# A change to a kernel

A Trainium2 kernel in raw Bass. Each change is traced through the code before it is run; then its result is given, and at the end why.

## The inputs

From the reference program:

~~~python
kernel_name = 'mk_cond_resid_d2_seqx_r8_15dd5c'
~~~

The reference program's inputs, by name, type and shape:

~~~text
x: float32 [128, 32, 512]
itok_B_0_2: int32 [128]
itok_B_78_3631: int32 [128]
L0_cond_W: float32 [512, 512]
L0_cond_lora_A: float32 [5, 512, 32]
L0_cond_lora_B_w: float32 [512, 32]
L1_cond_log_dt: float32 [32]
L1_cond_C: float32 [32, 64, 2]
L1_cond_log_A_real: float32 [32, 64]
L1_cond_A_imag: float32 [32, 64]
L1_cond_D: float32 [32]
~~~

## The kernel

This version passes the check below.

~~~python
from contextlib import ExitStack
import math
import concourse.bass as bass
from concourse import mybir
F32 = mybir.dt.float32
F32R = mybir.dt.float32r
BF16 = mybir.dt.bfloat16
I32 = mybir.dt.int32
ALU = mybir.AluOpType
ACT = mybir.ActivationFunctionType
P = 128
H = 32
L = 512
CH = L // P
NLAB = 5
RANK = 32
LOW = (NLAB - 1) * RANK
LORA_SCALING = 0.5
NST = 64
LB = 32
LA = L // LB
HG = P // LA
NG = H // HG
PADK = P + L
GH = 4
GROUPS = H // GH
HALF = L // 2
RAW, TR, XR, LEAD = 4, 5, 4, 3
WARM = 6
ACT_KGEN, DVE_KGEN, PE_KGEN = 2, 3, 4
BETWEEN = {}
ROUND = 1.5 * 2.0 ** 23
LN2_HI = 0.693145751953125
LN2_LO = 1.42860682030941723e-6
def conditioned_residual(nc, xt, idx, wt, a_lab, ab, b3, log_dt, ssm, d_skip, out):
    ctx = ExitStack()
    with ctx:
        def sb(name, shape, dt=F32):
            return ctx.enter_context(nc.sbuf_tensor(name, shape, dt))
        def ps(name, shape):
            return ctx.enter_context(nc.psum_tensor(name, shape, F32))
        def sem(name):
            return ctx.enter_context(nc.semaphore(name))
        x_all = sb("x_all", [P, H, L])
        x_hi = sb("x_hi", [P, 2 * GH, L], F32R)
        x_lo = sb("x_lo", [P, 2 * GH, L], F32R)
        xs_hi = sb("xs_hi", [P, XR, L], F32R)
        xs_lo = sb("xs_lo", [P, XR, L], F32R)
        w_raw = sb("w_raw", [P, CH, L])
        w_hi = sb("w_hi", [P, CH, L], F32R)
        w_lo = sb("w_lo", [P, CH, L], F32R)
        a_raw = sb("a_raw", [P, CH, NLAB, RANK])
        a_diff = sb("a_diff", [P, CH, LOW])
        a_hi = sb("a_hi", [P, CH, LOW], F32R)
        a_lo = sb("a_lo", [P, CH, LOW], F32R)
        ab_raw = sb("ab_raw", [RANK, 2, L])
        b_raw = sb("b_raw", [3 * RANK, L])
        b_stack = sb("b_stack", [3 * RANK, L], F32R)
        low_sel = sb("low_sel", [RANK, GH, P])
        low_stack = sb("low_stack", [3 * RANK, 2, L], F32R)
        warm = sb("warm", [P, L], BF16)
        ident = sb("ident", [P, P], BF16)
        ident2 = sb("ident2", [P, P], BF16)
        idx_i = sb("idx_i", [P, 2, P], I32)
        idx_f = sb("idx_f", [P, 2, P])
        lab_neg = sb("lab_neg", [P, P])
        lab_of = sb("lab_of", [P, 1])
        lab_mask = sb("lab_mask", [P, P], I32)
        l_iota = sb("l_iota", [P, CH])
        len_mask = sb("len_mask", [P, CH, P], I32)
        logs = sb("logs", [P, 2, H])
        prm = sb("prm", [P, 3, H])
        d_row = sb("d_row", [1, H])
        ex = sb("ex", [P, 2, H])
        e_k = sb("e_k", [P, 2, H])
        e_r = sb("e_r", [P, 2, H])
        e_p = sb("e_p", [P, 2, H])
        e_i = sb("e_i", [P, 2, H], I32)
        half_a = sb("half_a", [P, H])
        re_dta = sb("re_dta", [P, H])
        turns = sb("turns", [P, H])
        tmp = sb("tmp", [P, 12, H])
        recip = sb("recip", [P, H])
        ramp_b = sb("ramp_b", [P, LB])
        ramp_a = sb("ramp_a", [P, LA])
        shift = sb("shift", [P, 2])
        sign = sb("sign", [P, 1])
        NQ, NP = H * LB, H * LA
        k_d = sb("k_d", [1, H, LA])
        k_one = sb("k_one", [1, HG])
        k_sb = sb("k_sb", [P, NG, HG * LB])
        zeros = sb("zeros", [H, P])
        with ExitStack() as early:
            def sb_early(name, shape):
                return early.enter_context(nc.sbuf_tensor(name, shape, F32))
            phase = sb_early("phase", [P, NQ + 2 * NP + 2 * H])
            whole = sb_early("whole", [P, NQ + 2 * NP + 2 * H])
            mag = sb_early("mag", [P, NQ + NP])
        t_hi = sb("t_hi", [P, TR, L], F32R)
        t_lo = sb("t_lo", [P, TR, L], F32R)
        t_raw = w_raw
        k_pad = nc.dram_tensor("k_pad", (H, PADK), F32).ap()
        y_ps = ps("y_ps", [P, CH, L])
        low_ps = ps("low_ps", [P, 2, L])
        k_pst = ps("k_ps", [P, 2, L])
        k_ps = k_pst[:].rearrange("p b (g n) -> p (b g) n", n=HG * LB)
        y2_ps = [k_pst[:, 0, :], k_pst[:, 1, :]]
        fold_ps = [k_pst[:, 0, :], k_pst[:, 1, :], low_ps[:, 0, :], low_ps[:, 1, :]]
        x0_load = [sem(f"x0_load{c}") for c in range(CH)]
        x_load = [sem(f"x_load{g}") for g in range(1, GROUPS)]
        w_load = [sem(f"w_load{c}") for c in range(CH)]
        a_load = sem("a_load")
        ab_load = sem("ab_load")
        idx_load = sem("idx_load")
        prm_load = sem("prm_load")
        t_load = [sem(f"t_load{i}") for i in range(RAW)]
        k_stored = sem("k_stored")
        zeros_stored = sem("zeros_stored")
        out_stored = sem("out_stored")
        warm_zero = sem("warm_zero")
        consts = sem("consts")
        ident_zero = sem("ident_zero")
        b_load = sem("b_load")
        b_hi_done = sem("b_hi_done")
        b_lo_done = sem("b_lo_done")
        a_diffed = sem("a_diffed")
        a_hi_done = sem("a_hi_done")
        a_lo_done = sem("a_lo_done")
        folded = sem("folded")
        w_sum = sem("w_sum")
        w_hi_done = sem("w_hi_done")
        w_lo_done = sem("w_lo_done")
        dve_own = sem("dve_own")
        masks = sem("masks")
        x_hi_done = sem("x_hi_done")
        x_lo_done = sem("x_lo_done")
        x_used = sem("x_used")
        low_done = sem("low_done")
        low_read = sem("low_read")
        lowst_hi = sem("lowst_hi")
        lowst_hi2 = sem("lowst_hi2")
        lowst_lo = sem("lowst_lo")
        y_done = sem("y_done")
        y_read = sem("y_read")
        pool_own = sem("pool_own")
        k_args = sem("k_args")
        k_funcs = sem("k_funcs")
        k_den = sem("k_den")
        k_recip = sem("k_recip")
        k_factors = sem("k_factors")
        k_product = sem("k_product")
        k_out = sem("k_out")
        xs_hi_done = sem("xs_hi_done")
        xs_lo_done = sem("xs_lo_done")
        t_hi_done = sem("t_hi_done")
        t_lo_done = sem("t_lo_done")
        y2_done = sem("y2_done")
        o_done = sem("o_done")
        block = ctx.enter_context(nc.Block())
        def f32(ap):
            return ap.bitcast(F32)
        def cols(c):
            return slice(c * P, (c + 1) * P)
        def heads_of(g):
            return slice(GH * g, GH * g + GH)
        def buf_of(g):
            return slice(GH * (g % 2), GH * (g % 2) + GH)
        def split_count(g):
            return CH + 2 * g
        def heads_between(g):
            at = sum(sum(BETWEEN[i]) for i in BETWEEN if i < g)
            a, b, c = BETWEEN.get(g, (0, 0, 0))
            return range(at, at + a), range(at + a, at + a + b), range(at + a + b, at + a + b + c)
        TAIL = sum(sum(n) for n in BETWEEN.values())
        LAST = H - 1
        @block.sync
        def _(sp):
            def load_x(g):
                sp.dma_start(x_all[:, heads_of(g), :], xt[:, heads_of(g), :]).then_inc(x_load[g - 1], 16)
            sp.dma_start(ab_raw[:], ab).then_inc(ab_load, 16)
            for c in range(CH):
                sp.dma_start(x_all[:, 0:GH, cols(c)], xt[:, 0:GH, cols(c)]).then_inc(x0_load[c], 16)
            for half in range(2):
                rows = slice(NST * half, NST * half + NST)
                sp.dma_start(logs[rows, 1, :], ssm[:, 0, :]).then_inc(prm_load, 16)
                sp.dma_start(prm[rows, :, :], ssm[:, 1:4, :]).then_inc(prm_load, 16)
            sp.dma_start(logs[:, 0, :], log_dt.rearrange("(o h) -> o h", o=1).broadcast_to([P, H]))\
                .then_inc(prm_load, 16)
            sp.dma_start(d_row[:], d_skip.rearrange("(o h) -> o h", o=1)).then_inc(prm_load, 16)
            sp.dma_start(b_raw[:], b3).then_inc(b_load, 16)
            load_x(1)
            sp.dma_start(idx_i[:], idx.rearrange("(o t) b -> o t b", o=1).broadcast_to([P, 2, P])).then_inc(idx_load, 16)
            for g in range(2, GROUPS):
                load_x(g)
            sp.wait_ge(consts, 3)
            sp.dma_start(k_pad[:, L:PADK], zeros[:]).then_inc(zeros_stored, 16)
            sp.wait_ge(k_out, 1)
            for j in range(HG):
                rows = k_pad[j:H:HG, 0:L].rearrange("g (a b) -> a g b", b=LB)
                sp.dma_start(rows, k_sb[LA * j:LA * j + LA, :, LB * j:LB * j + LB]).then_inc(k_stored, 16)
            sp.wait_ge(k_stored, 16 * HG)
            sp.wait_ge(zeros_stored, 16)
            def load_t(k):
                if k >= RAW:
                    sp.wait_ge(t_lo_done, k - RAW + 1)
                window = bass.AP(k_pad.tensor, k * PADK, [[1, P], [1, L]])
                sp.dma_start(t_raw[:, k % RAW, :], window).then_inc(t_load[k % RAW], 16)
            AHEAD = RAW + TR - 2
            for k in range(AHEAD):
                load_t(k)
            for h in range(LAST):
                if AHEAD + h < H:
                    load_t(AHEAD + h)
                sp.wait_ge(o_done, h + 1)
                sp.dma_start(out[:, h, :], x_all[:, h, :]).then_inc(out_stored, 16)
            sp.wait_ge(o_done, H)
            sp.dma_start(out[:, LAST, HALF:L], x_all[:, LAST, HALF:L]).then_inc(out_stored, 16)
            sp.wait_ge(o_done, H + 1)
            sp.dma_start(out[:, LAST, 0:HALF], x_all[:, LAST, 0:HALF]).then_inc(out_stored, 16)
            sp.wait_ge(out_stored, 16 * (H + 1))
        @block.gpsimd
        def _(pool):
            own = [0]
            def step(ins):
                own[0] += 1
                ins.then_inc(pool_own, 1)
                pool.wait_ge(pool_own, own[0])
            g = nc.gpsimd
            for i, (tile, one) in enumerate(((ident, 1.0), (ident2, 2.0))):
                g.memset(tile[:], 0.0).then_inc(ident_zero, 1)
                pool.wait_ge(ident_zero, i + 1)
                g.affine_select(out=tile[:], in_=tile[:], compare_op=ALU.not_equal, fill=one, base=0,
                                pattern=[[-1, P]], channel_multiplier=1).then_inc(consts, 1)
            g.memset(zeros[:], 0.0).then_inc(consts, 1)
            g.memset(low_sel[:], 0.0).then_inc(consts, 1)
            for q in range(NLAB - 1):
                step(g.memset(lab_of[q * RANK:(q + 1) * RANK, :], q + 1.0))
            g.iota(l_iota[:], pattern=[[P, CH]], base=0, channel_multiplier=1,
                   allow_small_or_imprecise_dtypes=True).then_inc(consts, 1)
            step(g.iota(ramp_b[:], pattern=[[-1, LB]], base=LB - 1, channel_multiplier=0,
                        allow_small_or_imprecise_dtypes=True))
            step(g.iota(ramp_a[:], pattern=[[-LB, LA]], base=LB * (LA - 1), channel_multiplier=0,
                        allow_small_or_imprecise_dtypes=True))
            step(g.memset(shift[:], 0.0))
            step(g.memset(shift[0:NST, 0:1], 0.25))
            step(g.memset(shift[NST:P, 1:2], 0.25))
            step(g.memset(sign[0:NST, :], 1.0))
            step(g.memset(sign[NST:P, :], -1.0))
            step(g.memset(k_d[:], 0.0))
            step(g.memset(k_one[:], 1.0))
            pool.wait_ge(prm_load, 16 * 6)
            def ts(o, i, s1, s2, op0, op1):
                step(g.tensor_scalar(o, i, s1, s2, op0, op1))
            def tt(o, a, b, op):
                step(g.tensor_tensor(o, a, b, op))
            ts(k_d[:, :, LA - 1], d_row[:], 1.0, 1.0, ALU.add, ALU.mult)
            ts(logs[:], logs[:], -87.0, 88.0, ALU.max, ALU.min)
            ts(e_k[:], logs[:], 1.0 / math.log(2.0), ROUND, ALU.mult, ALU.add)
            ts(e_k[:], e_k[:], 1.0, -ROUND, ALU.mult, ALU.add)
            ts(e_p[:], e_k[:], -LN2_HI, 0.0, ALU.mult, ALU.add)
            tt(e_r[:], logs[:], e_p[:], ALU.add)
            ts(e_p[:], e_k[:], -LN2_LO, 0.0, ALU.mult, ALU.add)
            tt(e_r[:], e_r[:], e_p[:], ALU.add)
            ts(e_p[:], e_r[:], 1.0 / math.factorial(7), 1.0 / math.factorial(6), ALU.mult, ALU.add)
            for n in range(5, -1, -1):
                tt(e_p[:], e_p[:], e_r[:], ALU.mult)
                ts(e_p[:], e_p[:], 1.0, 1.0 / math.factorial(n), ALU.mult, ALU.add)
            ts(e_i[:], e_k[:], 127.0, float(2 ** 23), ALU.add, ALU.mult)
            tt(ex[:], e_p[:], e_i[:].bitcast(F32), ALU.mult)
            dt, neg_re = ex[:, 0, :], ex[:, 1, :]
            a_im, c_re, c_im = prm[:, 0, :], prm[:, 1, :], prm[:, 2, :]
            tt(re_dta[:], dt, neg_re, ALU.mult)
            ts(re_dta[:], re_dta[:], -1.0, 0.0, ALU.mult, ALU.add)
            ts(half_a[:], re_dta[:], 0.5, 0.0, ALU.mult, ALU.add)
            tt(turns[:], a_im, dt, ALU.mult)
            ts(turns[:], turns[:], 1.0 / (2.0 * math.pi), 0.0, ALU.mult, ALU.add)
            def outer(o, v, ramp, n):
                tt(o.rearrange("p (h n) -> p h n", n=n), v.unsqueeze(2).to_broadcast([P, H, n]),
                   ramp.unsqueeze(1).to_broadcast([P, H, n]), ALU.mult)
            q_at, u_at, v_at, s_at = 0, NQ, NQ + NP, NQ + 2 * NP
            outer(phase[:, q_at:u_at], turns[:], ramp_b[:], LB)
            outer(phase[:, u_at:v_at], turns[:], ramp_a[:], LA)
            ts(phase[:, v_at:s_at], phase[:, u_at:v_at], shift[:, 1:2], 1.0, ALU.add, ALU.mult)
            ts(phase[:, q_at:v_at], phase[:, q_at:v_at], shift[:, 0:1], 1.0, ALU.add, ALU.mult)
            ts(phase[:, s_at:s_at + H], turns[:], 0.5, 0.0, ALU.mult, ALU.add)
            ts(phase[:, s_at + H:], turns[:], 1.0, 0.0, ALU.mult, ALU.add)
            ts(whole[:], phase[:], 1.0, ROUND, ALU.mult, ALU.add)
            ts(whole[:], whole[:], 1.0, -ROUND, ALU.mult, ALU.add)
            tt(phase[:], phase[:], whole[:], ALU.subtract)
            outer(mag[:, 0:NQ], re_dta[:], ramp_b[:], LB)
            outer(mag[:, NQ:NQ + NP], re_dta[:], ramp_a[:], LA)
            g.nop().then_inc(k_args, 1)
            pool.wait_ge(k_funcs, 3)
            tanh, sin_half, sin_one = half_a[:], phase[:, s_at:s_at + H], phase[:, s_at + H:]
            q = phase[:, q_at:u_at]
            u, v = phase[:, u_at:v_at], phase[:, v_at:s_at]
            T = [tmp[:, i, :] for i in range(12)]
            tt(T[0], neg_re, neg_re, ALU.mult)
            tt(T[1], a_im, a_im, ALU.mult)
            tt(T[0], T[0], T[1], ALU.add)
            ts(T[1], tanh, -1.0, 1.0, ALU.mult, ALU.add)
            own[0] += 1
            g.tensor_tensor(T[2], T[0], T[1], ALU.mult).then_inc(pool_own, 1)
            pool.wait_ge(pool_own, own[0])
            g.nop().then_inc(k_den, 1)
            ts(T[3], tanh, 1.0, 0.0, ALU.add, ALU.add)
            tt(T[4], sin_half, sin_half, ALU.mult)
            tt(T[4], T[4], T[3], ALU.mult)
            tt(T[4], tanh, T[4], ALU.subtract)
            ts(T[4], T[4], 2.0, 0.0, ALU.mult, ALU.add)
            tt(T[5], T[3], sin_one, ALU.mult)
            tt(T[6], T[5], a_im, ALU.mult)
            tt(T[7], T[4], neg_re, ALU.mult)
            tt(T[6], T[6], T[7], ALU.subtract)
            tt(T[7], T[5], neg_re, ALU.mult)
            tt(T[8], T[4], a_im, ALU.mult)
            tt(T[7], T[7], T[8], ALU.add)
            tt(T[8], c_re, T[6], ALU.mult)
            tt(T[9], c_im, T[7], ALU.mult)
            tt(T[9], T[8], T[9], ALU.add)
            tt(T[8], c_re, T[7], ALU.mult)
            tt(T[10], c_im, T[6], ALU.mult)
            tt(T[10], T[8], T[10], ALU.subtract)
            pool.wait_ge(k_recip, 1)
            ts(recip[:], recip[:], 2.0, 0.0, ALU.mult, ALU.add)
            tt(T[9], T[9], recip[:], ALU.mult)
            ts(T[9], T[9], sign[:], 1.0, ALU.mult, ALU.mult)
            tt(T[10], T[10], recip[:], ALU.mult)
            tt(q, q, mag[:, 0:NQ], ALU.mult)
            tt(u, u, mag[:, NQ:NQ + NP], ALU.mult)
            tt(v, v, mag[:, NQ:NQ + NP], ALU.mult)
            def by_head(o, i, c):
                tt(o.rearrange("p (h n) -> p h n", n=LA), i.rearrange("p (h n) -> p h n", n=LA),
                   c.unsqueeze(2).to_broadcast([P, H, LA]), ALU.mult)
            by_head(u, u, T[9])
            by_head(v, v, T[10])
            own[0] += 1
            g.tensor_tensor(u, u, v, ALU.add).then_inc(pool_own, 1)
            pool.wait_ge(pool_own, own[0])
            g.nop().then_inc(k_factors, 1)
            for k in range(H):
                pool.wait_ge(t_hi_done, k + 1)
                if k >= TR:
                    pool.wait_ge(y2_done, k - TR + 1)
                g.tensor_tensor(t_lo[:, k % TR, :], t_raw[:, k % RAW, ::-1], f32(t_hi[:, k % TR, :]),
                                ALU.subtract).then_inc(t_lo_done, 1)
        @block.scalar
        def _(act):
            s = nc.scalar
            def load_w(c):
                act.dma_start(w_raw[:, c, :], wt[cols(c), :]).then_inc(w_load[c], 16)
            def split_chunk_hi(c):
                act.wait_ge(x0_load[c], 16)
                s.copy(x_hi[:, 0:GH, cols(c)], x_all[:, 0:GH, cols(c)]).then_inc(x_hi_done, 1)
                act.wait_ge(w_sum, c + 1)
                s.copy(w_hi[:, c, :], w_raw[:, c, :]).then_inc(w_hi_done, 1)
            for c in range(CH):
                load_w(c)
            act.dma_start(a_raw[:], a_lab).then_inc(a_load, 16)
            for c in range(CH):
                split_chunk_hi(c)
            act.wait_ge(a_diffed, 1)
            s.copy(a_hi[:], a_diff[:]).then_inc(a_hi_done, 1)
            act.wait_ge(b_load, 16)
            s.mul(b_stack[:], b_raw[:], LORA_SCALING).then_inc(b_hi_done, 1)
            def split_x_hi(g, pair):
                act.wait_ge(x_load[g - 1], 16)
                if g >= 2:
                    act.wait_ge(x_used, g - 1)
                b, h = GH * (g % 2) + 2 * pair, GH * g + 2 * pair
                s.copy(x_hi[:, b:b + 2, :], x_all[:, h:h + 2, :]).then_inc(x_hi_done, 1)
            def stack_low(g):
                act.wait_ge(low_read, (NLAB - 1) * (g + 1))
                if g >= 2:
                    act.wait_ge(y_done, CH * (g - 1))
                sel = low_sel[:].rearrange("r h b -> r (h b)")
                s.copy(low_stack[0:RANK, g % 2, :], sel).then_inc(lowst_hi, 1)
                s.copy(low_stack[2 * RANK:3 * RANK, g % 2, :], sel).then_inc(lowst_hi2, 1)
            def evict(g, d):
                act.wait_ge(y_done, CH * g + d + 1)
                s.copy(x_all[:, heads_of(g), cols(d)], y_ps[:, d, :].rearrange("p (h b) -> p h b", b=P))\
                    .then_inc(y_read, 1)
            def split_xs_hi(h):
                act.wait_ge(y_read, CH * (h // GH + 1))
                if h >= XR:
                    act.wait_ge(y2_done, h - XR + 1)
                s.copy(xs_hi[:, h % XR, :], x_all[:, h, :]).then_inc(xs_hi_done, 1)
            def split_t_hi(k):
                act.wait_ge(t_load[k % RAW], 16 * (k // RAW + 1))
                if k >= TR:
                    act.wait_ge(y2_done, k - TR + 1)
                s.copy(t_hi[:, k % TR, :], t_raw[:, k % RAW, ::-1]).then_inc(t_hi_done, 1)
            def ahead(h):
                if h + LEAD < H:
                    split_t_hi(h + LEAD)
                    split_xs_hi(h + LEAD)
            first = min(BETWEEN, default=GROUPS - 1)
            for g in range(GROUPS):
                if g + 1 < GROUPS:
                    split_x_hi(g + 1, 0)
                    split_x_hi(g + 1, 1)
                if g == first:
                    for h in range(LEAD):
                        split_t_hi(h)
                        split_xs_hi(h)
                stack_low(g)
                if g == PE_KGEN:
                    act.wait_ge(k_product, 1)
                    s.copy(k_sb[:], k_ps).then_inc(k_out, 1)
                if g == ACT_KGEN:
                    act.wait_ge(k_args, 1)
                    s.activation(half_a[:], half_a[:], ACT.Tanh).then_inc(k_funcs, 1)
                    s.activation(mag[:], mag[:], ACT.Exp).then_inc(k_funcs, 1)
                after_1, after_2, after_3 = heads_between(g)
                evict(g, 0)
                evict(g, 1)
                if g == ACT_KGEN:
                    s.activation(phase[:], phase[:], ACT.Sin, scale=2.0 * math.pi).then_inc(k_funcs, 1)
                for h in after_1:
                    ahead(h)
                evict(g, 2)
                for h in after_2:
                    ahead(h)
                evict(g, 3)
                for h in after_3:
                    ahead(h)
            for h in range(TAIL, H):
                ahead(h)
        @block.tensor
        def _(pe):
            mm = nc.tensor.matmul
            pe.wait_ge(warm_zero, 1)
            for _ in range(WARM):
                mm(low_ps[:, 0, :], warm[:, 0:P], warm[:], start=True, stop=True)
            def fold(c):
                mm(fold_ps[c], ab_raw[:, 0, cols(c)], ab_raw[:, 1, :], start=True, stop=False, skip_group_check=True)
                mm(fold_ps[c][:, cols(c)], ident[:], ident2[:], start=False, stop=True,
                   skip_group_check=True).then_inc(folded, 1)
            pe.wait_ge(ab_load, 16)
            pe.wait_ge(consts, 2)
            fold(0)
            fold(1)
            def moving(t, g, c):
                return t[:, buf_of(g), cols(c)]
            def by_head(o):
                return o.rearrange("p (h b) -> p h b", b=P)
            def low(g, c):
                o = by_head(low_ps[:, g % 2, :])
                mm(o, a_hi[:, c, :], moving(x_hi, g, c), start=(c == 0), stop=False)
                mm(o, a_lo[:, c, :], moving(x_hi, g, c), start=False, stop=False)
                return mm(o, a_hi[:, c, :], moving(x_lo, g, c), start=False, stop=(c == CH - 1))
            def base(g, d, c):
                o = by_head(y_ps[:, d, :])
                mm(o, w_hi[:, c, cols(d)], moving(x_hi, g, c), start=(c == 0), stop=False, skip_group_check=True)
                mm(o, w_lo[:, c, cols(d)], moving(x_hi, g, c), start=False, stop=False, skip_group_check=True)
                return mm(o, w_hi[:, c, cols(d)], moving(x_lo, g, c), start=False, stop=False, skip_group_check=True)
            def times_b(g, d):
                pe.wait_ge(lowst_hi2, g + 1)
                pe.wait_ge(lowst_lo, g + 1)
                mm(y_ps[:, d, :], b_stack[:, cols(d)], low_stack[:, g % 2, :], start=False, stop=True,
                   skip_group_check=True).then_inc(y_done, 1)
            def chunk(c):
                pe.wait_ge(x_hi_done, c + 1)
                pe.wait_ge(w_hi_done, c + 1)
                for d in range(CH):
                    mm(by_head(y_ps[:, d, :]), w_hi[:, c, cols(d)], moving(x_hi, 0, c), start=(c == 0), stop=False,
                       skip_group_check=True)
                pe.wait_ge(x_lo_done, c + 1)
                for d in range(CH):
                    mm(by_head(y_ps[:, d, :]), w_hi[:, c, cols(d)], moving(x_lo, 0, c), start=False, stop=False,
                       skip_group_check=True)
                pe.wait_ge(w_lo_done, c + 1)
                for d in range(CH):
                    last = mm(by_head(y_ps[:, d, :]), w_lo[:, c, cols(d)], moving(x_hi, 0, c), start=False, stop=False,
                              skip_group_check=True)
                return last
            def low_group(g):
                pe.wait_ge(x_hi_done, split_count(g))
                pe.wait_ge(x_lo_done, split_count(g))
                if g >= 2:
                    pe.wait_ge(low_read, (NLAB - 1) * (g - 1))
                for c in range(CH):
                    last = low(g, c)
                last.then_inc(low_done, 1)
            def base_of(g, d):
                pe.wait_ge(y_read, CH * (g - 1) + d + 1)
                for c in range(CH):
                    last = base(g, d, c)
                return last
            def k_matmuls():
                pe.wait_ge(k_factors, 1)
                for n in range(NG):
                    pq = phase[:, NQ + n * HG * LA:NQ + (n + 1) * HG * LA]
                    mm(k_ps[:, n, :], pq, phase[:, n * HG * LB:(n + 1) * HG * LB], start=True, stop=False,
                       skip_group_check=True)
                    at_zero = k_ps[:, n, :].rearrange("p (h b) -> p h b", b=LB)[:, :, LB - 1]
                    last = mm(at_zero, k_d[:, n * HG:(n + 1) * HG, :].rearrange("o h a -> o (h a)"),
                              k_one[:], start=False, stop=True, skip_group_check=True)
                last.then_inc(k_product, 1)
            def blocks(o, h, lag, first, n, ends):
                b, u = h % XR, h % TR
                x = slice((first - lag) * P, (first - lag + n) * P)
                mm(o, t_hi[:, u, cols(lag)], xs_hi[:, b, x], start=(lag == 0), stop=False, skip_group_check=True)
                mm(o, t_lo[:, u, cols(lag)], xs_hi[:, b, x], start=False, stop=False, skip_group_check=True)
                return mm(o, t_hi[:, u, cols(lag)], xs_lo[:, b, x], start=False, stop=ends, skip_group_check=True)
            def wait_head(h):
                pe.wait_ge(xs_hi_done, h + 1)
                pe.wait_ge(xs_lo_done, h + 1)
                pe.wait_ge(t_hi_done, h + 1)
                pe.wait_ge(t_lo_done, h + 1)
                if h >= 2:
                    pe.wait_ge(o_done, h - 1)
            def pass2(h):
                wait_head(h)
                for lag in range(CH):
                    last = blocks(y2_ps[h % 2][:, lag * P:L], h, lag, lag, CH - lag, lag == CH - 1)
                last.then_inc(y2_done, 1)
            chunk(0)
            fold(2)
            chunk(1)
            fold(3)
            chunk(2)
            pe.wait_ge(a_hi_done, 1)
            pe.wait_ge(a_lo_done, 1)
            pe.wait_ge(x_hi_done, CH)
            pe.wait_ge(x_lo_done, CH)
            pe.wait_ge(w_sum, CH)
            for c in range(CH):
                last = low(0, c)
            last.then_inc(low_done, 1)
            chunk(3).then_inc(x_used, 1)
            low_group(1)
            pe.wait_ge(b_hi_done, 1)
            pe.wait_ge(b_lo_done, 1)
            for d in range(CH):
                times_b(0, d)
            for g in range(1, GROUPS):
                after_1, after_2, after_3 = heads_between(g)
                if g > 1:
                    low_group(g)
                base_of(g, 0)
                base_of(g, 1)
                if g == PE_KGEN:
                    k_matmuls()
                times_b(g, 0)
                times_b(g, 1)
                for h in after_1:
                    pass2(h)
                base_of(g, 2)
                times_b(g, 2)
                for h in after_2:
                    pass2(h)
                base_of(g, 3).then_inc(x_used, 1)
                times_b(g, 3)
                for h in after_3:
                    pass2(h)
            for h in range(TAIL, LAST):
                pass2(h)
            wait_head(LAST)
            for lag in range(CH):
                first = max(2, lag)
                last = blocks(y2_ps[1][:, first * P:L], LAST, lag, first, CH - first, lag == CH - 1)
            last.then_inc(y2_done, 1)
            pe.wait_ge(o_done, LAST)
            for lag in range(2):
                last = blocks(y2_ps[0][:, lag * P:HALF], LAST, lag, lag, 2 - lag, lag == 1)
            last.then_inc(y2_done, 1)
        @block.vector
        def _(dve):
            v = nc.vector
            own = [0]
            def step(ins):
                own[0] += 1
                ins.then_inc(dve_own, 1)
                dve.wait_ge(dve_own, own[0])
            def split_chunk(c):
                dve.wait_ge(folded, c + 1)
                dve.wait_ge(w_load[c], 16)
                v.scalar_tensor_tensor(w_raw[:, c, :], fold_ps[c], LORA_SCALING, w_raw[:, c, :], ALU.mult, ALU.add)\
                    .then_inc(w_sum, 1)
                dve.wait_ge(x_hi_done, c + 1)
                v.tensor_tensor(x_lo[:, 0:GH, cols(c)], x_all[:, 0:GH, cols(c)],
                                f32(x_hi[:, 0:GH, cols(c)]), ALU.subtract).then_inc(x_lo_done, 1)
                dve.wait_ge(w_hi_done, c + 1)
                v.tensor_tensor(w_lo[:, c, :], w_raw[:, c, :], f32(w_hi[:, c, :]), ALU.subtract)\
                    .then_inc(w_lo_done, 1)
            v.memset(warm[:], 0.0).then_inc(warm_zero, 1)
            mid, lo = slice(RANK, 2 * RANK), slice(2 * RANK, 3 * RANK)
            for c in range(CH):
                split_chunk(c)
                if c == 2:
                    dve.wait_ge(a_load, 16)
                    v.tensor_tensor(a_diff[:].rearrange("p c (n r) -> p c n r", r=RANK), a_raw[:, :, 1:NLAB, :],
                                    a_raw[:, :, 0:1, :].to_broadcast([P, CH, NLAB - 1, RANK]),
                                    ALU.subtract).then_inc(a_diffed, 1)
            dve.wait_ge(a_hi_done, 1)
            v.tensor_tensor(a_lo[:], a_diff[:], f32(a_hi[:]), ALU.subtract).then_inc(a_lo_done, 1)
            dve.wait_ge(b_hi_done, 1)
            v.scalar_tensor_tensor(b_stack[lo, :], b_raw[lo, :], LORA_SCALING, f32(b_stack[lo, :]),
                                   ALU.mult, ALU.subtract).then_inc(b_lo_done, 1)
            dve.wait_ge(idx_load, 16)
            dve.wait_ge(consts, 5)
            lab_f, len_f = idx_f[:, 0, :], idx_f[:, 1, :]
            step(v.tensor_copy(idx_f[:], idx_i[:]))
            step(v.tensor_scalar(lab_neg[:], lab_f, 0.0, float(NLAB), ALU.is_lt, ALU.mult))
            step(v.tensor_tensor(lab_f, lab_f, lab_neg[:], ALU.add))
            step(v.tensor_scalar(lab_f, lab_f, 0.0, float(NLAB - 1), ALU.max, ALU.min))
            step(v.tensor_scalar(lab_mask[:], lab_f, lab_of[:], None, ALU.is_equal))
            def split_x_lo(g, pair):
                dve.wait_ge(x_hi_done, split_count(g - 1) + pair + 1)
                b, h = GH * (g % 2) + 2 * pair, GH * g + 2 * pair
                v.tensor_tensor(x_lo[:, b:b + 2, :], x_all[:, h:h + 2, :], f32(x_hi[:, b:b + 2, :]),
                                ALU.subtract).then_inc(x_lo_done, 1)
            def select_low(g):
                dve.wait_ge(low_done, g + 1)
                if g > 0:
                    dve.wait_ge(lowst_hi2, g)
                for q in range(NLAB - 1):
                    rows = slice(q * RANK, (q + 1) * RANK)
                    v.copy_predicated(
                        low_sel[:], lab_mask[rows, :].unsqueeze(1).to_broadcast([RANK, GH, P]),
                        low_ps[rows, g % 2, :].rearrange("p (h b) -> p h b", b=P)).then_inc(low_read, 1)
                    dve.wait_ge(low_read, (NLAB - 1) * g + q + 1)
                dve.wait_ge(lowst_hi, g + 1)
                v.tensor_tensor(low_stack[mid, g % 2, :], low_sel[:].rearrange("r h b -> r (h b)"),
                                f32(low_stack[0:RANK, g % 2, :]), ALU.subtract).then_inc(lowst_lo, 1)
            def split_xs_lo(h):
                dve.wait_ge(xs_hi_done, h + 1)
                v.tensor_tensor(xs_lo[:, h % XR, :], x_all[:, h, :], f32(xs_hi[:, h % XR, :]),
                                ALU.subtract).then_inc(xs_lo_done, 1)
            mask = len_mask[:].rearrange("p d b -> p (d b)")
            def merge(h):
                if h + LEAD < H:
                    split_xs_lo(h + LEAD)
                dve.wait_ge(y2_done, h + 1)
                v.copy_predicated(x_all[:, h, :], mask, y2_ps[h % 2]).then_inc(o_done, 1)
            first = min(BETWEEN, default=GROUPS - 1)
            for g in range(GROUPS):
                select_low(g)
                if g + 1 < GROUPS:
                    split_x_lo(g + 1, 0)
                    split_x_lo(g + 1, 1)
                if g == 0:
                    for d in range(CH):
                        step(v.tensor_scalar(len_mask[:, d, :], len_f, l_iota[:, d:d + 1], None, ALU.is_gt))
                if g == DVE_KGEN:
                    dve.wait_ge(k_den, 1)
                    v.reciprocal(recip[:], tmp[:, 2, :]).then_inc(k_recip, 1)
                if g == first:
                    for h in range(LEAD):
                        split_xs_lo(h)
                for heads in heads_between(g):
                    for h in heads:
                        merge(h)
            for h in range(TAIL, LAST):
                merge(h)
            for n, c in enumerate((slice(HALF, L), slice(0, HALF))):
                dve.wait_ge(y2_done, H + n)
                v.copy_predicated(x_all[:, LAST, c], mask[:, c], y2_ps[1 - n][:, c]).then_inc(o_done, 1)
def kernel(x, itok_B_0_2, itok_B_78_3631, L0_cond_W, L0_cond_lora_A, L0_cond_lora_B_w,
           L1_cond_log_dt, L1_cond_C, L1_cond_log_A_real, L1_cond_A_imag, L1_cond_D):
    import numpy as np
    import concourse.bacc as bacc
    from concourse.bass_utils import run_bass_kernel_spmd
    C = np.asarray(L1_cond_C)
    ssm = np.stack([np.asarray(L1_cond_log_A_real).T, np.asarray(L1_cond_A_imag).T,
                    C[:, :, 0].T, C[:, :, 1].T], axis=1)
    A = np.asarray(L0_cond_lora_A)
    arrays = {
        "xt": np.asarray(x).reshape(P, H, CH, P).transpose(3, 1, 2, 0).reshape(P, H, L),
        "idx": np.stack([np.asarray(itok_B_0_2), np.asarray(itok_B_78_3631)], axis=0),
        "wt": np.asarray(L0_cond_W).T,
        "a_lab": A.reshape(NLAB, CH, P, RANK).transpose(2, 1, 0, 3),
        "ab": np.stack([A[0].T, np.asarray(L0_cond_lora_B_w).T], axis=1),
        "b3": np.tile(np.asarray(L0_cond_lora_B_w).T, (3, 1)),
        "log_dt": np.asarray(L1_cond_log_dt),
        "ssm": ssm,
        "d_skip": np.asarray(L1_cond_D),
    }
    arrays = {"in_" + k: np.ascontiguousarray(v) for k, v in arrays.items()}
    nc = bacc.Bacc("TRN2", target_bir_lowering=False, num_devices=1)
    args = [nc.dram_tensor(k, v.shape, mybir.dt.from_np(v.dtype), kind="ExternalInput").ap()
            for k, v in arrays.items()]
    out = nc.dram_tensor("out_0", (P, H, L), F32, kind="ExternalOutput").ap()
    conditioned_residual(nc, *args, out)
    r = run_bass_kernel_spmd(nc, [arrays], core_ids=[0])
    return np.ascontiguousarray(r.results[0]["out_0"].reshape(P, H, CH, P).transpose(3, 1, 2, 0).reshape(P, H, L))
~~~

## The check

Each version is built for the chip and then run in the instruction-level simulator with its race detector on. The run must end, and the outputs must be finite and agree with the reference within bounds. A version can fail by a data race, a semaphore race, a deadlock, NaN or inf, wrong values, a read of memory that it has not written, or a refusal by the build. The simulator fills memory that was never written with NaN and refuses most reads of bytes that still belong to an earlier tile. The race detector takes semaphore waits and drains, with what follows from them, as order. Queue order serves between TensorE's matmuls and transposes, except in the row-tile case below; on another engine it does not order a compute instruction's write after an earlier compute instruction's read, whatever the distance. It also counts as data races, when nothing orders them, two engines on one PSUM bank and 32-partition quadrant, reads included; two matmuls from different row tiles of one tiling mode into one bank and quadrant; and two Pool instructions in which different Q7 cores both read or both write the same 16 partitions, the cores being counted from each operand's start partition. A wait on an engine's compute instruction covers its earlier compute instructions. Most reads of SBUF or PSUM bytes last written under another tensor's name are refused, padding included.

## Change 1, to the kernel above

~~~diff
--- before.py
+++ after.py
@@ -26,13 +26,14 @@
 GROUPS = H // GH
 HALF = L // 2
 RAW, TR, XR, LEAD = 4, 5, 4, 3
-WARM = 6
+WARM = 7
 ACT_KGEN, DVE_KGEN, PE_KGEN = 2, 3, 4
+MASK_GROUP = 5
 BETWEEN = {}
 ROUND = 1.5 * 2.0 ** 23
 LN2_HI = 0.693145751953125
 LN2_LO = 1.42860682030941723e-6
-def conditioned_residual(nc, xt, idx, wt, a_lab, ab, b3, log_dt, ssm, d_skip, out):
+def conditioned_residual(nc, xt, idx, wt, a_lab, ab, log_dt, ssm, d_skip, out):
     ctx = ExitStack()
     with ctx:
         def sb(name, shape, dt=F32):
@@ -53,8 +54,7 @@
         a_diff = sb("a_diff", [P, CH, LOW])
         a_hi = sb("a_hi", [P, CH, LOW], F32R)
         a_lo = sb("a_lo", [P, CH, LOW], F32R)
-        ab_raw = sb("ab_raw", [RANK, 2, L])
-        b_raw = sb("b_raw", [3 * RANK, L])
+        ab_raw = sb("ab_raw", [P, P + L])
         b_stack = sb("b_stack", [3 * RANK, L], F32R)
         low_sel = sb("low_sel", [RANK, GH, P])
         low_stack = sb("low_stack", [3 * RANK, 2, L], F32R)
@@ -120,7 +120,6 @@
         warm_zero = sem("warm_zero")
         consts = sem("consts")
         ident_zero = sem("ident_zero")
-        b_load = sem("b_load")
         b_hi_done = sem("b_hi_done")
         b_lo_done = sem("b_lo_done")
         a_diffed = sem("a_diffed")
@@ -159,6 +158,8 @@
         block = ctx.enter_context(nc.Block())
         def f32(ap):
             return ap.bitcast(F32)
+        def y_bank(g, d):
+            return k_pst[:, d, :] if g == 1 and d < 2 else y_ps[:, d, :]
         def cols(c):
             return slice(c * P, (c + 1) * P)
         def heads_of(g):
@@ -187,7 +188,6 @@
             sp.dma_start(logs[:, 0, :], log_dt.rearrange("(o h) -> o h", o=1).broadcast_to([P, H]))\
                 .then_inc(prm_load, 16)
             sp.dma_start(d_row[:], d_skip.rearrange("(o h) -> o h", o=1)).then_inc(prm_load, 16)
-            sp.dma_start(b_raw[:], b3).then_inc(b_load, 16)
             load_x(1)
             sp.dma_start(idx_i[:], idx.rearrange("(o t) b -> o t b", o=1).broadcast_to([P, 2, P])).then_inc(idx_load, 16)
             for g in range(2, GROUPS):
@@ -361,8 +361,8 @@
                 split_chunk_hi(c)
             act.wait_ge(a_diffed, 1)
             s.copy(a_hi[:], a_diff[:]).then_inc(a_hi_done, 1)
-            act.wait_ge(b_load, 16)
-            s.mul(b_stack[:], b_raw[:], LORA_SCALING).then_inc(b_hi_done, 1)
+            act.wait_ge(ab_load, 16)
+            s.mul(b_stack[:], ab_raw[0:3 * RANK, P:P + L], LORA_SCALING).then_inc(b_hi_done, 1)
             def split_x_hi(g, pair):
                 act.wait_ge(x_load[g - 1], 16)
                 if g >= 2:
@@ -378,7 +378,7 @@
                 s.copy(low_stack[2 * RANK:3 * RANK, g % 2, :], sel).then_inc(lowst_hi2, 1)
             def evict(g, d):
                 act.wait_ge(y_done, CH * g + d + 1)
-                s.copy(x_all[:, heads_of(g), cols(d)], y_ps[:, d, :].rearrange("p (h b) -> p h b", b=P))\
+                s.copy(x_all[:, heads_of(g), cols(d)], y_bank(g, d).rearrange("p (h b) -> p h b", b=P))\
                     .then_inc(y_read, 1)
             def split_xs_hi(h):
                 act.wait_ge(y_read, CH * (h // GH + 1))
@@ -432,14 +432,14 @@
             pe.wait_ge(warm_zero, 1)
             for _ in range(WARM):
                 mm(low_ps[:, 0, :], warm[:, 0:P], warm[:], start=True, stop=True)
-            def fold(c):
-                mm(fold_ps[c], ab_raw[:, 0, cols(c)], ab_raw[:, 1, :], start=True, stop=False, skip_group_check=True)
+            pe.wait_ge(ab_load, 16)
+            for c in range(CH):
+                r = slice(RANK * c, RANK * c + RANK)
+                mm(fold_ps[c], ab_raw[r, 0:P], ab_raw[r, P:P + L], start=True, stop=False, skip_group_check=True)
+            pe.wait_ge(consts, 2)
+            for c in range(CH):
                 mm(fold_ps[c][:, cols(c)], ident[:], ident2[:], start=False, stop=True,
                    skip_group_check=True).then_inc(folded, 1)
-            pe.wait_ge(ab_load, 16)
-            pe.wait_ge(consts, 2)
-            fold(0)
-            fold(1)
             def moving(t, g, c):
                 return t[:, buf_of(g), cols(c)]
             def by_head(o):
@@ -450,14 +450,14 @@
                 mm(o, a_lo[:, c, :], moving(x_hi, g, c), start=False, stop=False)
                 return mm(o, a_hi[:, c, :], moving(x_lo, g, c), start=False, stop=(c == CH - 1))
             def base(g, d, c):
-                o = by_head(y_ps[:, d, :])
+                o = by_head(y_bank(g, d))
                 mm(o, w_hi[:, c, cols(d)], moving(x_hi, g, c), start=(c == 0), stop=False, skip_group_check=True)
                 mm(o, w_lo[:, c, cols(d)], moving(x_hi, g, c), start=False, stop=False, skip_group_check=True)
                 return mm(o, w_hi[:, c, cols(d)], moving(x_lo, g, c), start=False, stop=False, skip_group_check=True)
             def times_b(g, d):
                 pe.wait_ge(lowst_hi2, g + 1)
                 pe.wait_ge(lowst_lo, g + 1)
-                mm(y_ps[:, d, :], b_stack[:, cols(d)], low_stack[:, g % 2, :], start=False, stop=True,
+                mm(y_bank(g, d), b_stack[:, cols(d)], low_stack[:, g % 2, :], start=False, stop=True,
                    skip_group_check=True).then_inc(y_done, 1)
             def chunk(c):
                 pe.wait_ge(x_hi_done, c + 1)
@@ -483,12 +483,16 @@
                     last = low(g, c)
                 last.then_inc(low_done, 1)
             def base_of(g, d):
-                pe.wait_ge(y_read, CH * (g - 1) + d + 1)
+                if g == 2 and d < 2:
+                    pe.wait_ge(y_read, d + 1)
+                elif g > 1 or d >= 2:
+                    pe.wait_ge(y_read, CH * (g - 1) + d + 1)
                 for c in range(CH):
                     last = base(g, d, c)
                 return last
             def k_matmuls():
                 pe.wait_ge(k_factors, 1)
+                pe.wait_ge(y_read, CH + 2)
                 for n in range(NG):
                     pq = phase[:, NQ + n * HG * LA:NQ + (n + 1) * HG * LA]
                     mm(k_ps[:, n, :], pq, phase[:, n * HG * LB:(n + 1) * HG * LB], start=True, stop=False,
@@ -516,9 +520,7 @@
                     last = blocks(y2_ps[h % 2][:, lag * P:L], h, lag, lag, CH - lag, lag == CH - 1)
                 last.then_inc(y2_done, 1)
             chunk(0)
-            fold(2)
             chunk(1)
-            fold(3)
             chunk(2)
             pe.wait_ge(a_hi_done, 1)
             pe.wait_ge(a_lo_done, 1)
@@ -530,14 +532,19 @@
             last.then_inc(low_done, 1)
             chunk(3).then_inc(x_used, 1)
             low_group(1)
+            base_of(1, 0)
+            base_of(1, 1)
             pe.wait_ge(b_hi_done, 1)
             pe.wait_ge(b_lo_done, 1)
             for d in range(CH):
                 times_b(0, d)
-            for g in range(1, GROUPS):
+            base_of(1, 2)
+            base_of(1, 3).then_inc(x_used, 1)
+            for d in range(CH):
+                times_b(1, d)
+            for g in range(2, GROUPS):
                 after_1, after_2, after_3 = heads_between(g)
-                if g > 1:
-                    low_group(g)
+                low_group(g)
                 base_of(g, 0)
                 base_of(g, 1)
                 if g == PE_KGEN:
@@ -596,7 +603,7 @@
             dve.wait_ge(a_hi_done, 1)
             v.tensor_tensor(a_lo[:], a_diff[:], f32(a_hi[:]), ALU.subtract).then_inc(a_lo_done, 1)
             dve.wait_ge(b_hi_done, 1)
-            v.scalar_tensor_tensor(b_stack[lo, :], b_raw[lo, :], LORA_SCALING, f32(b_stack[lo, :]),
+            v.scalar_tensor_tensor(b_stack[lo, :], ab_raw[lo, P:P + L], LORA_SCALING, f32(b_stack[lo, :]),
                                    ALU.mult, ALU.subtract).then_inc(b_lo_done, 1)
             dve.wait_ge(idx_load, 16)
             dve.wait_ge(consts, 5)
@@ -636,11 +643,14 @@
                 v.copy_predicated(x_all[:, h, :], mask, y2_ps[h % 2]).then_inc(o_done, 1)
             first = min(BETWEEN, default=GROUPS - 1)
             for g in range(GROUPS):
+                if g == 0:
+                    split_x_lo(1, 0)
+                    split_x_lo(1, 1)
                 select_low(g)
-                if g + 1 < GROUPS:
+                if 0 < g < GROUPS - 1:
                     split_x_lo(g + 1, 0)
                     split_x_lo(g + 1, 1)
-                if g == 0:
+                if g == MASK_GROUP:
                     for d in range(CH):
                         step(v.tensor_scalar(len_mask[:, d, :], len_f, l_iota[:, d:d + 1], None, ALU.is_gt))
                 if g == DVE_KGEN:
@@ -671,8 +681,8 @@
         "idx": np.stack([np.asarray(itok_B_0_2), np.asarray(itok_B_78_3631)], axis=0),
         "wt": np.asarray(L0_cond_W).T,
         "a_lab": A.reshape(NLAB, CH, P, RANK).transpose(2, 1, 0, 3),
-        "ab": np.stack([A[0].T, np.asarray(L0_cond_lora_B_w).T], axis=1),
-        "b3": np.tile(np.asarray(L0_cond_lora_B_w).T, (3, 1)),
+        "ab": np.concatenate([A[0].reshape(CH, P, RANK).transpose(0, 2, 1).reshape(CH * RANK, P),
+                              np.tile(np.asarray(L0_cond_lora_B_w).T, (CH, 1))], axis=1),
         "log_dt": np.asarray(L1_cond_log_dt),
         "ssm": ssm,
         "d_skip": np.asarray(L1_cond_D),
~~~

### Trace

1. The diff, hunk by hunk.
 - Constants: `WARM` 6 to 7; new `MASK_GROUP = 5`; argument `b3` dropped.
 - `ab_raw` becomes `[P, P + L]` = [128, 640] fp32; `b_raw` goes.
 - Semaphore `b_load` goes.
 - `y_bank(g, d)`: `k_pst` bank d for g = 1, d < 2, otherwise `y_ps` bank d.
 - sync: the `b_raw` load is removed.
 - scalar: `s.mul` waits `ab_load` and reads `ab_raw[0:96, 128:640]`; `evict` reads `y_bank`.
 - tensor: four K=32 fold matmuls at rows 32c, then four identity matmuls, all before `chunk(0)`; `base` and `times_b` use `y_bank`; `base_of` has new waits; `k_matmuls` also waits `y_read` 6; group 1 is unrolled around `times_b(0, d)`.
 - vector: `b_stack[lo]` is computed from `ab_raw`; `split_x_lo(1, *)` goes before `select_low(0)`; `len_mask` is built at g = 5.
 - host: `ab` is packed as [128, 640].

2. Packed data. Row 32c+r, column p of the first part is `A[0][128c+p, r]`. The old operand `ab_raw[:, 0, cols(c)]` held `A[0].T[r, 128c+p]`, the same number. The second part is B transposed, [32, 512], repeated four times. So `ab_raw[r, P:P + L]` is B.T for each c, and rows 0:96 equal the old `b3`. The DRAM shape and the tile shape are both [128, 640].

3. Who writes `ab_raw` before its reads? One DMA increments `ab_load` by 16. PE waits 16, ACT waits 16, and DVE reads rows 64:96 after `b_hi_done`, which ACT raises after its own wait. The DVE inputs `ab_raw[lo]` and `b_stack[lo]` both start at partition 64, so the quadrants match. SBUF use falls from 6144 to 2560 bytes per partition for these tensors.

4. Fold matmuls and row tiles. The four K=32 matmuls start at partitions 0, 32, 64 and 96, all legal row tile positions, and lhsT and rhs start on the same partition. Do two different row tiles share a bank? Their outputs are `k_pst` 0, `k_pst` 1, `low_ps` 0 and `low_ps` 1: four distinct banks. The next writer of each bank is the identity matmul with K=128, which uses the full array. That is another tiling mode, not a second row tile of the 32-row mode. The Trainium skill (the TensorE page) states that matmuls start and complete in program order. The old fold(0) already put a K=32 and a K=128 matmul in one bank, though both from row 0, so tiles 32, 64 and 96 against the full tile are the slightly new part. The warm matmuls (K=128) precede the K=32 one in `low_ps` 0 in the same way. The collision rule named in the check covers one tiling mode only, so nothing fires.

5. Accumulation in the folds. Each `start=True` clears only its own bank, then the identity matmul adds into `cols(c)` with `start=False`. The bank's bits were set by the 512-column matmul, so it adds. `folded` reaches c+1 after bank c's identity matmul, and DVE reads bank c only then; PE's later identity matmuls go to other banks.

6. Reuse of the fold banks. `low(0, c)` writes `low_ps` 0 after `pe.wait_ge(w_sum, CH)`, hence after all four DVE reads. `low_group(1)` (`low_ps` 1), `base_of(1, 0)` and `base_of(1, 1)` (`k_pst` 0 and 1) come later on PE and inherit that wait. This answers the question why `base_of(1, 0)` may run without a `y_read` wait. The K=1 matmuls of `k_matmuls` are also ordered behind the fold tiles by it.

7. Operands of `base_of(1, *)`. `low_group(1)` waited for `x_hi_done` and `x_lo_done` 6 = `split_count(1)`; the w splits were waited for in chunks 0 to 3. `x_lo_done` 5 and 6 come from `split_x_lo(1, 0)` and `(1, 1)`, now before `select_low(0)`. They wait `x_hi_done` 5 and 6, which ACT raises from `split_x_hi(1, *)` before `stack_low(0)`; those need only the x load and the preceding conversions. No cycle there.

8. PE order round group 0 and 1.
 - `times_b(0, 0..3)` needs `lowst_hi2` 1 and `lowst_lo` 1: DVE `select_low(0)` needs `low_done` 1, raised earlier; ACT `stack_low(0)` needs `low_read` 4.
 - `base_of(1, 2)` takes the elif with d = 2 and waits `y_read` 3; `base_of(1, 3)` waits 4. ACT's evict(0, 0..3) need `y_done` 1 to 4, all issued earlier on PE.
 - `times_b(1, d)` needs `lowst_hi2` 2. ACT first does `split_x_hi(2, *)`, needing `x_used` 1 from `chunk(3)`, then `stack_low(1)`, needing `low_read` 8. DVE `select_low(1)` needs `low_done` 2, raised before. All advance.

9. Partial sums in between. `k_pst` 0 and 1 hold group 1 from `base_of(1, 0/1)` until `times_b(1, 0/1)`; between them PE writes only `y_ps`. The bits stay set, so `start=False` adds. evict(1, 0) waits `y_done` 5 and reads `k_pst` 0, matching `y_bank(1, 0)`; evict(1, 1) waits 6.

10. Group 2. `base_of(2, 0)` writes `y_ps` 0, last read by evict(0, 0), and waits `y_read` 1; d = 1 waits 2. Both were actually reached, since `base_of(1, 3)` waited 4. ACT may still be reading `k_pst` 0, `k_pst` 1, `y_ps` 2 or 3 for group 1, different banks. `base_of(2, 2)` waits 7 and (2, 3) waits 8, hence after evict(1, 2) and (1, 3). `base_of(3, 0)` waits 9, behind evict(2, 0). Middle and last groups use the old formula.

11. Buffers. `x_used` is still 1 after `chunk(3)` and 2 after `base_of(1, 3)`; `split_x_hi(3)` waits 2, behind every group 1 read of x buffer 1. `stack_low(2)` waits `y_done` 4, `stack_low(3)` 8, covering `times_b(0)` and `times_b(1)`. `low_group(2)` waits `low_read` 4 before `low_ps` 0. x_all heads 4 to 7 are overwritten by evict(1), whose `y_done` follows PE's wait on `x_lo_done`.

12. `k_matmuls` at g = 4 waits `y_read` 6, so evict(1, 0) and (1, 1) have read `k_pst`. The later y2 use is behind `k_out` through the t loads, untouched.

13. `len_mask` at g = 5. `idx_f` and `l_iota` are ready (`idx_load`, consts 5), and `own` keeps counting in step. The first merge follows the g loop, since `BETWEEN` is empty; g = 5 is below `GROUPS` = 8. For g = 1..6 `split_x_lo(g+1)` runs, so groups 2 to 7 are all split once.

14. Removed blocks: fold(2) and fold(3) carried no waits of their own, and `b_load` has no remaining user. PE still waits `consts` 2 before reading the identities.

15. Weighing. No fault was found. The riskiest new accesses are the K=32 row tiles followed by full-array identity matmuls in one bank, closed by distinct `fold_ps[c]` per row tile and in-order PE, and group 1's use of `k_pst`, closed by `pe.wait_ge(w_sum, CH)` before and `pe.wait_ge(y_read, CH + 2)` after. The forecast is a pass.

Verdict before the run: it passes the check (chance of passing: 90 in 100).

### Result

The version failed with a data race.

~~~text
RaceCondition: Single-core race (core 0)
WRITE(low_sel) without proper synchronization with prior op READ(low_sel) which is DVE instruction #28, but this WRITE is only synchronized with DVE instructions through #27.
Prior Instruction I-2130 : DVE TensorTensor wait:S[lowst_hi]>=1 out=[dt.float32r@low_stack_set+32768:[[1024, 32], [1, 512]]] in=[dt.float32@low_sel_set:[[512, 32], [1, 512]], dt.float32@low_stack_set:[[1024, 32], [1, 512]]] op=AluOpType.subtract  update:S[lowst_lo]++1
Current Instruction I-2133 : DVE CopyPredicated wait:S[lowst_hi2]>=1 out=[dt.float32@low_sel_set:[[512, 32], [1, 512]]] in=[dt.int32@lab_mask_set:[[128, 32], [0, 4], [1, 128]], dt.float32@low_ps_set+512:[[1024, 32], [1, 512]]]  update:S[low_read]++1
~~~

## Trying a fix

`select_low(1)` starts overwriting `low_sel` (I-2133) while only DVE instructions through #27 are ordered before it. Counting DVE work gives 1 memset, 12 chunk splits, 3 A and B instructions, 5 label steps and 2 `split_x_lo`, 23 in all. Then #24 to #27 are the four `copy_predicated` of `select_low(0)`, covered by `low_read` 4, and #28 is the subtraction I-2130 that reads `low_sel`. Before the change, `split_x_lo(1, *)` followed that subtraction, so `x_lo_done` 6, `low_group(1)` and `low_done` 2 covered it, as did the `len_mask` steps. Moving both away removed each cover; `lowst_hi2` 1 covers only ACT. Later groups keep the split between selections. A repair must order #28 before the write; waiting for `lowst_lo` g keeps both moves.

~~~diff
--- before.py
+++ after.py
@@ -623,4 +623,5 @@
                 if g > 0:
                     dve.wait_ge(lowst_hi2, g)
+                    dve.wait_ge(lowst_lo, g)
                 for q in range(NLAB - 1):
                     rows = slice(q * RANK, (q + 1) * RANK)
~~~

`lowst_lo` rises once per group, on the very subtraction that reads `low_sel`, so waiting for g before group g's first write closes the race for every group. The increment is earlier in DVE's own order and its needs, `lowst_hi` g among them, come before, so no deadlock arises. No space is added. The remaining risk is a later fault hidden so far, in group 1's `k_pst` banks or the late `len_mask`; their waits recount correctly. Chance of passing: 93 in 100.

The patched version passed the check.

The run confirms that waiting for `lowst_lo` g cures the fault; it was not run on a chip. The try's "`lowst_hi2` 1 covers only ACT" is false: ACT raises it after `low_read` 4, so it also implies DVE through #27. Only g = 1 lacked the order. Elsewhere the wait adds none. Both moves stay.

## Why change 1 failed

The deciding rule is the check's: on VectorE, queue order does not order a write after an earlier read. From g = 2 on, `low_done` g + 1 also follows `times_b(g - 1, d)` and its `lowst_lo` wait on PE, a second protection. `low_group(1)` comes before `times_b(0, d)`, so the first trip has no such help.

On a chip, the Trainium skill's model of held Vector instructions settles it: #28 writes from partition 32 and I-2133 from 0, so I-2133 starts only once #28 has finished. Only the checker objects; not run on a chip.

The trace in hindsight. No step visited the pair on `low_sel`. Step 7 took up the move of `split_x_lo(1, 0)` and `(1, 1)` "now before `select_low(0)`" and asked only about cycles: "No cycle there". That holds, but the ordering which the move cost was not asked about. Step 13 did the same for `len_mask`: "`own` keeps counting in step" counts the semaphore but not what its waits covered. Step 14 listed the waits of the removed folds, not those that left g = 0 with the moved blocks. Step 8 checked that `select_low(1)` gets `low_done` 2, not which DVE instructions that value implies.

The printed code showed it: after the change only the waits on `low_done` and `lowst_hi2` stand on DVE between the `tensor_tensor` of `select_low(0)` and the next `copy_predicated`. Step 15's forecast of a pass therefore fails. The patched version leaves the bank, `y_read`, `y_done` and byte figures of the trace as they were, and they hold when recounted.

To carry over. When instructions with increments or own-semaphore waits move out from between two uses of one buffer on an engine other than TensorE, recompute what the next writer's waits imply about the last reader. Do this through the other engines as well, for each trip, the first ones included.
